# A change to a kernel

A Trainium2 kernel in raw Bass. Each change is traced through the code before it is run; then its result is given, and at the end why.

## The inputs

From the reference program:

~~~python
kernel_name = 'mk_gps_d1_gnn_r32_9f9d51'
~~~

The reference program's inputs, by name, type and shape:

~~~text
x: float32 [625, 512]
src: int32 [10000]
dst: int32 [10000]
edge_attr_8: float32 [10000, 8]
edge_attr_8_n2: float32 [10000, 8]
L0_gnn_Wqkv: float32 [512, 1536]
L0_gnn_bqkv: float32 [1536]
L0_gnn_Wo: float32 [512, 512]
L0_gnn_bo: float32 [512]
L0_gnn_ln1_g: float32 [512]
L0_gnn_ln1_b: float32 [512]
L0_gnn_W1: float32 [512, 2048]
L0_gnn_b1: float32 [2048]
L0_gnn_W2: float32 [2048, 512]
L0_gnn_b2: float32 [512]
L0_gnn_ln2_g: float32 [512]
L0_gnn_ln2_b: float32 [512]
L0_mix_ln1_g: float32 [2, 512]
L0_mix_ln1_b: float32 [2, 512]
L0_mix_ln2_g: float32 [2, 512]
L0_mix_ln2_b: float32 [2, 512]
L0_mix_Wq: float32 [2, 512, 512]
L0_mix_bq: float32 [2, 512]
L0_mix_Wk: float32 [2, 512, 512]
L0_mix_bk: float32 [2, 512]
L0_mix_Wv: float32 [2, 512, 512]
L0_mix_bv: float32 [2, 512]
L0_mix_Wo: float32 [2, 512, 512]
L0_mix_bo: float32 [2, 512]
L0_mix_proj: float32 [2, 256, 64]
L0_mix_W1: float32 [2, 512, 2048]
L0_mix_b1: float32 [2, 2048]
L0_mix_W2: float32 [2, 2048, 512]
L0_mix_b2: float32 [2, 512]
L0_ffn_gate_w: float32 [512, 16]
L0_ffn_gate_b: float32 [16]
L0_ffn_shared_w1: float32 [512, 768]
L0_ffn_shared_b1: float32 [768]
L0_ffn_shared_w2: float32 [384, 512]
L0_ffn_shared_b2: float32 [512]
L0_ffn_shared_act: float32 [5]
L0_ffn_expert_w1: float32 [16, 512, 768]
L0_ffn_expert_b1: float32 [16, 768]
L0_ffn_expert_w2: float32 [16, 384, 512]
L0_ffn_expert_b2: float32 [16, 512]
L0_ffn_expert_act: float32 [16, 5]
~~~

## The kernel

This version passes the check below. Parts that the changes do not touch are left out, as marked.

~~~python
from contextlib import ExitStack
import concourse.bass as bass
from concourse import mybir
# ... lines 4 to 9 stand in the diff
AX_X = mybir.AxisListType.X
RMAX = bass.bass_isa.ReduceOp.max
P, T = 125, 5
N = P * T
D, KD = 512, 4
H, DH = 8, 64
FF, FM = 2048, 16
NF = 256
NE, NI, KI = 16, 384, 3
LAYERS = 3
GNN = 2
EDGES = 10000
EB = EDGES // P
EG = 4
PAIRS = N * N
# ... lines 25 to 36 stand in the diff
        self.banks, self.filled, self.drained, self.at = banks, filled, drained, {}
    def add(self, job):
        assert job not in self.at, job
        self.at[job] = len(self.at)
# ... lines 41 to 43 left out
    def count(self, job):
        return self.at[job] + 1
def columns(c):
    t0, t1 = CHUNKS[c]
    return t0 * P, t1 * P
def gps_layer(nc, A, out):
    ctx = ExitStack()
# ... lines 51 to 56 stand in the diff
        slot_in = nc.dram_tensor("slot_in", (BLOCKS * BLOCK, D), F32, kind="Internal").ap()
        slot_out = nc.dram_tensor("slot_out", (BLOCKS * BLOCK, D), F32, kind="Internal").ap()
# ... lines 59 to 74 stand in the diff
        spare = sb("spare", [P, 1])
        CTX = sb("CTX", [128, 2, 2, DH + 1])
# ... lines 77 to 102 left out
        before = sb("before", [P, EB])
# ... lines 104 to 106 left out
        pairmax = sb("pairmax", [P, 4, 2])
        negmax = sb("negmax", [P, 4])
# ... lines 109 to 114 stand in the diff
        CTXT = YTFREE[0:DH + 1, 2 * N:2 * N + 2 * NF].rearrange("p (s n) -> p s n", s=2)
# ... lines 116 to 122 stand in the diff
        QPT = [TRB[:, s * 1250:(s + 1) * 1250] for s in range(2)]
        O = Z
        XAGAIN = QK[0:P].rearrange("p a k n -> p (a k n)")[:, 0:T * D].rearrange("p (t d) -> p t d", t=T)
        QT, KT = QK[:, 0], QK[:, 1]
        PAIRW = [ARENA[0:P, s * 5000:(s + 1) * 5000].rearrange("p (s h) -> p s h", h=H) for s in range(2)]
        QODD = YT
        AGG = ZB[:, 0:KD * N].rearrange("p (k n) -> p k n", k=KD)
        TS = [EXPB[0:P, s * 625:(s + 1) * 625] for s in range(4)]
        PT = [TRB[0:P, s * 625:(s + 1) * 625].rearrange("p (s d) -> p s d", s=T) for s in range(2)]
        NEG = [TRB[0:P, 1250 + s * 625:1250 + (s + 1) * 625] for s in range(2)]
# ... lines 133 to 139 stand in the diff
        RA = Ring(banks[0:4], act_filled, act_drained)
        RV = Ring(banks[4:8], vec_filled, vec_drained)
        vec_step, act_step, pool_step = sem("vec_step"), sem("act_step"), sem("pool_step")
        x_loaded, rows_loaded, rowb_loaded, rowb_again = sem("x_loaded"), sem("rows_loaded"), sem("rowb_loaded"), sem("rowb_again")
        edges_loaded, attrs_loaded = sem("edges_loaded"), sem("attrs_loaded")
        proj_loaded = sem("proj_loaded")
        consts_ready, zero_ready = sem("consts_ready"), sem("zero_ready")
        table_zeroed, slots_zeroed = sem("table_zeroed"), sem("slots_zeroed")
        w_loaded = [sem(f"w_loaded{i}") for i in range(WSLOTS)]
        var_ready, std_ready, xn_ready, z_ready = sem("var_ready"), sem("std_ready"), sem("xn_ready"), sem("z_ready")
        resid_ready = sem("resid_ready")
        squares_ready = sem("squares_ready")
        kmax_part, kdiag_ready, kbias_ready, qbias_ready = sem("kmax_part"), sem("kdiag_ready"), sem("kbias_ready"), sem("qbias_ready")
        kexp_done, kcol_ready, kp_ready = sem("kexp_done"), sem("kcol_ready"), sem("kp_ready")
        edge_attr_ready, edge_max_part, edge_max_all = sem("edge_attr_ready"), sem("edge_max_part"), sem("edge_max_all")
        edge_sub_ready, edge_exp_ready, edge_parts_ready, idx_ready = sem("edge_sub_ready"), sem("edge_exp_ready"), sem("edge_parts_ready"), sem("idx_ready")
# ... lines 156 to 161 stand in the diff
        SW1 = WFREE[:, 0:KD * 2 * NI].rearrange("p (k n) -> p k n", k=KD)
        GATEW = WFREE[:, 3072:3136].rearrange("p (k e) -> p k e", k=KD)
# ... lines 164 to 225 left out
        chunk_last = {}
# ... lines 227 to 234 left out
        def col(name, L, k):
            c = col_at[name, L] + k
# ... lines 237 to 242 stand in the diff
        @block.tensor
        def _(pe):
            seen = {}
            def wait(s, n):
                if seen.get(s.name, 0) < n:
                    pe.wait_ge(s, n)
                    seen[s.name] = n
            def bank_for(ring, job):
                n = ring.add(job)
                if n >= 4:
                    wait(ring.drained, n - 3)
# ... lines 254 to 261 stand in the diff
                        ring = RV if k % 2 == 0 else RA
                        b = bank_for(ring, (tag, L, c, k))
                        for t in range(t0, t1):
# ... lines 265 to 278 stand in the diff
            b = bank_for(RV, ("cols",))
            pe.transpose(b[:, 0:n_cols], VROWS[0:n_cols, :], ident[0:n_cols, 0:n_cols]).then_inc(vec_filled, 1)
# ... lines 281 to 284 left out
            ins.then_inc(vec_filled, 1)
            def edge_group(g):
                b = bank_for(RV, ("keys", g))
                wait(edge_exp_ready, 1)
                for j in range(EG):
                    ins = pe.transpose(b[0:P, j * P:(j + 1) * P], key[:, g * EG + j:g * EG + j + 1].to_broadcast([P, P]),
                                       ident[0:P, 0:P])
                ins.then_inc(vec_filled, 1)
            def edge_sums(g):
                b = bank_for(RV, ("sums", g))
                ready(RV, ("keys", g))
                wait(edge_parts_ready, 1)
                for j in range(EG):
                    ins = pe.matmul(b[0:P, j * 3 * H:(j + 1) * 3 * H], SAME[g % 2][:, j, :],
                                    EAP[:, g * EG + j].rearrange("p c h -> p (c h)"), start=True, stop=True)
                ins.then_inc(vec_filled, 1)
            for L in range(LAYERS):
# ... lines 302 to 324 stand in the diff
                    ready(RV, ("q", L, KD - 1, 1))
                    def features(tag, x, hp, t):
                        b = bank_for(RA, (tag, L, hp, t))
                        pe.matmul(b[0:P, :], x[:, hp, t * P:(t + 1) * P], PROJ[:, L % 2, :, :].rearrange("p c m -> p (c m)"),
                                  start=True, stop=True).then_inc(act_filled, 1)
                    def context(h):
# ... lines 331 to 333 left out
                        ins.then_inc(vec_filled, 1)
# ... lines 335 to 341 left out
                    def attend(h):
                        ready(RV, ("qt", L, h, 2))
                        ready(RV, ("ctx", L, h))
                        for c in range(2):
                            n0, n1 = columns(c)
# ... lines 347 to 362 left out
                    for q in range(2):
                        for c in range(2):
                            n0, n1 = columns(c)
# ... lines 366 to 407 left out
                else:
# ... lines 409 to 411 left out
                    def scores(i):
                        dt, h = divmod(i, H)
                        for c in range(2):
                            n0, n1 = columns(c)
# ... lines 416 to 426 left out
                    def gather_messages(i):
# ... lines 428 to 433 left out
                        ins.then_inc(act_filled, 1)
                    for i in range(T * H + 4):
                        if i < T * H:
                            scores(i)
                        if 0 <= i - 3 < T * H:
                            probs_turned(i - 3)
# ... lines 440 to 490 stand in the diff
                for k in range(KD):
                    ins = pe.matmul(b[0:P, t * NE:(t + 1) * NE], YT[:, k, t * P:(t + 1) * P], GATEW[:, k, :],
                                    start=(k == 0), stop=(k == KD - 1))
            ins.then_inc(vec_filled, 1)
# ... lines 495 to 568 left out
        def _(sp):
            x_rows = A["x"].rearrange("(t p) d -> p t d", p=P)
            sp.dma_start(Z, x_rows).then_inc(x_loaded, 16)
            for group, prefix, names in (("mix", "L0_mix_", ("ln1_g", "ln1_b", "bq", "bk", "ln2_g", "ln2_b", "b1")),
                                         ("gnn", "L0_gnn_", ("ln1_g", "ln1_b", "bq", "bk", "ln2_g", "ln2_b", "b1"))):
                for name in names:
# ... lines 575 to 584 left out
                    sp.dma_start(VROWS[r0:r0 + v.shape[0], :], v).then_inc(rows_loaded, 16)
            for c in range(2):
                sp.dma_start(PROJR[:, :, :, c, :], A["L0_mix_proj"].rearrange("l (a p) d -> p l a d", p=128)).then_inc(proj_loaded, 16)
            for row0, v in ((0, A["L0_ffn_expert_act"]), (NE, A["L0_ffn_shared_act"].unsqueeze(0))):
                sp.dma_start(PRM[row0:row0 + v.shape[0], 0:5], v).then_inc(prm_in, 16)
            def load_chunk(c):
                L, j = divmod(c, WPER)
                mixed = L != GNN
                if j < 3:
                    src = (A["L0_mix_" + ("Wq", "Wk", "Wv")[j]][L] if mixed
# ... lines 595 to 618 stand in the diff
            sp.dma_start(SW2, A["L0_ffn_shared_w2"].rearrange("(k p) n -> p k n", p=128)).then_inc(ffn_w_loaded, 16)
            sp.dma_start(SB1, A["L0_ffn_shared_b1"].partition_broadcast(P)).then_inc(ffn_b_loaded, 16)
            sp.dma_start(SB2, A["L0_ffn_shared_b2"].partition_broadcast(P)).then_inc(ffn_b_loaded, 16)
            sp.dma_start(GATEB, A["L0_ffn_gate_b"].partition_broadcast(P)).then_inc(ffn_b_loaded, 16)
            sp.wait_ge(prm_stored, 16)
            sp.dma_start(SACT, act_table[NE].partition_broadcast(P)).then_inc(ffn_b_loaded, 16)
# ... lines 625 to 649 left out
        def _(pool):
# ... lines 651 to 675 left out
            for b in range(BLOCKS):
                pool.dma_start(slot_in[b * BLOCK:(b + 1) * BLOCK, :], zero[:, 0:D]).then_inc(slots_zeroed, 16)
# ... lines 678 to 681 left out
            for j in range(EB):
                pool.indirect_dma_start(out=pair_table[:, :], out_offset=bass.IndirectOffsetOnAxis(ap=idx[:, j:j + 1], axis=0),
                                        in_=VC[:, j, :], in_offset=None, compute_op=ALU.add).then_inc(scattered, 16)
# ... lines 685 to 691 stand in the diff
            load_pairs(1)
            for i in range(T * H):
                pool.wait_ge(rden_ready, i + 1)
# ... lines 695 to 701 stand in the diff
            pool.wait_ge(pool_step, 8)
# ... lines 703 to 731 left out
        def _(act):
            seen = {}
            steps = [0]
            def wait(s, n):
                if seen.get(s.name, 0) < n:
                    act.wait_ge(s, n)
                    seen[s.name] = n
            drained = [0]
            def fill_of(job):
                assert RA.at[job] == drained[0], (job, drained[0])
                drained[0] += 1
                wait(act_filled, RA.count(job))
                return RA.bank(job)
# ... lines 745 to 750 stand in the diff
                    for k in (1, 3):
                        b = fill_of((tag, L, c, k))
                        if tag == "y1":
                            g, bb = col("ln1_g", L, k), col("ln1_b", L, k)
                        elif tag == "y2":
# ... lines 756 to 775 stand in the diff
                    wait(vec_drained, RV.count(("q", L, KD - 1, 1)))
                    nc.scalar.activation(SQQ, QT, ACT.Square).then_inc(squares_ready, 1)
                    for hp in range(H // 2):
# ... lines 779 to 784 stand in the diff
                        for t in range(T):
                            b = fill_of(("qd", L, hp, t))
# ... lines 787 to 790 left out
                            ins.then_inc(act_drained, 1)
# ... lines 792 to 799 left out
                    for h in range(H):
# ... lines 801 to 804 left out
                        for c in range(2):
# ... lines 806 to 811 stand in the diff
                    nc.scalar.copy(QODD[64:128, :, :], QT[64:128, :, :]).then_inc(act_step, 1)
                    wait(act_step, 1)
                    nc.scalar.activation(QT[64:128, :, :], KT[64:128, :, :], ACT.Copy, scale=0.0).then_inc(queries_apart, 1)
                    for i in range(T * H + 4):
# ... lines 816 to 820 left out
                        if 0 <= i - 3 < T * H:
                            j = i - 3
                            for q, (s0, s1) in enumerate(((0, 4), (4, 5))):
                                b = fill_of(("pt", j, q))
                                if j >= 2:
                                    wait(act_filled, RA.count(("agg", j - 2)))
                                nc.scalar.copy(PT[j % 2][:, s0:s1, :], b[0:P, 0:(s1 - s0) * P].rearrange("p (s d) -> p s d", d=P))\
                                    .then_inc(act_drained, 1)
                        if 0 <= i - 4 < T * H:
                            j = i - 4
                            dt, h = divmod(j, H)
# ... lines 832 to 837 stand in the diff
                from_column_form("y2", L)
                for f in range(FM):
                    if L == 0 and f == 0:
# ... lines 841 to 843 left out
                        nc.scalar.activation(PRMT[:, 0:2], PRMT[:, 2:4], ACT.Ln, bias=1.0).then_inc(prm_step_a, 1)
                        wait(prm_done, 1)
# ... lines 846 to 856 stand in the diff
            nc.scalar.activation(LOGIT, LOGIT, ACT.Exp).then_inc(gate_exp, 1)
            for t in range(T):
                s = t % 2
                wait(sgate_ready, t + 1)
                nc.scalar.activation(SIG[s][0:P], GC[s][0:P], ACT.Sigmoid, scale=SACT[:, 0:1]).then_inc(ssig_ready, 1)
                b = fill_of(("st", t))
                if t >= 2:
                    wait(vec_filled, RV.count(("so", t - 2)))
                nc.scalar.copy(TET[s].rearrange("p (k n) -> p k n", k=KI)[:, :, 0:P], b[:, 0:KI * P].rearrange("p (k n) -> p k n", k=KI))\
                    .then_inc(act_drained, 1)
# ... lines 867 to 895 left out
        def _(dve):
            seen = {}
            steps = [0]
            drained = [0]
            V = nc.vector
            def wait(s, n):
                if seen.get(s.name, 0) < n:
                    dve.wait_ge(s, n)
                    seen[s.name] = n
# ... lines 905 to 908 left out
            def fill_of(job):
                assert RV.at[job] == drained[0], (job, drained[0])
                drained[0] += 1
                wait(vec_filled, RV.count(job))
                return RV.bank(job)
            def stats(src, t):
                then(V.bn_stats(st[:, t, :], src[:, t, :]))
                return V.bn_aggr(mv[:, t, :], st[:, t, :])
# ... lines 917 to 927 left out
            def from_column_form(tag, L):
                for c in range(2):
                    n0, n1 = columns(c)
                    for k in (0, 2):
                        b = fill_of((tag, L, c, k))
                        if tag in ("y1", "y2"):
                            name = "ln1" if tag == "y1" else "ln2"
                            V.tensor_scalar(YT[:, k, n0:n1], b[:, 0:n1 - n0], col(name + "_g", L, k), col(name + "_b", L, k),
# ... lines 936 to 941 stand in the diff
            V.memset(halves[:, :, :], 0.0).then_inc(vec_step, 1)
            V.memset(V1[:, :, :, DH:DH + 1], 1.0).then_inc(vec_step, 1)
            steps[0] = 4
            dve.wait_ge(vec_step, 4)
            for h in range(H):
                r0 = DH * (h % 2)
                V.memset(halves[r0:r0 + DH, h // 2, h:h + 1], 0.5).then_inc(vec_step, 1)
# ... lines 949 to 959 left out
            c0 = col_at["bk", 0]
# ... lines 961 to 964 left out
            def edge_same(g):
                b = fill_of(("keys", g))
                rows = b[0:P, 0:EG * P].rearrange("p (j q) -> p j q", j=EG)
                V.tensor_tensor(SAME[g % 2], rows, key[:, g * EG:(g + 1) * EG].unsqueeze(2).to_broadcast([P, EG, P]),
                                ALU.is_equal).then_inc(vec_drained, 1)
                wait(vec_drained, drained[0])
                then(V.tensor_tensor(SAMEL[g % 2], SAME[g % 2], lower[:, :].unsqueeze(1).to_broadcast([P, EG, P]), ALU.mult))
                V.tensor_reduce(before[:, g * EG:(g + 1) * EG], SAMEL[g % 2], AX_X, ALU.add).then_inc(vec_step, 1)
                steps[0] += 1
            def edge_take(g):
                b = fill_of(("sums", g))
                V.tensor_reduce(VC[:, g * EG:(g + 1) * EG, :], b[0:P, 0:EG * 3 * H].rearrange("p (j c h) -> p j h c", j=EG, c=3),
                                AX_X, ALU.add).then_inc(vec_drained, 1)
            for L in range(LAYERS):
                src = MX if L == 1 else XN
# ... lines 980 to 984 left out
                dst = XN if L == GNN else MX
# ... lines 986 to 989 left out
                resid = V.tensor_tensor(dst[:, :, :], src[:, :, :], ROWB[:, L % 2, 1, :].unsqueeze(1).to_broadcast([P, T, D]), ALU.add)
                resid.then_inc(vec_step, 1)
# ... lines 992 to 1007 stand in the diff
                    steps[0] += 1
                    then(V.tensor_copy(srcf[:, :], src_i[:, :]))
                    then(V.scalar_tensor_tensor(out=key[:, :], in0=key[:, :], scalar=float(N), in1=srcf[:, :], op0=ALU.mult, op1=ALU.add))
# ... lines 1011 to 1013 left out
                if L != GNN:
                    for h in range(H):
                        wait(act_drained, RA.count(("kd", L, h // 2, T - 1)))
                        V.tensor_reduce(KM[:, h:h + 1], KP[:, h, :, :], mybir.AxisListType.XY, ALU.max).then_inc(kmax_part, 1)
                    for q in range(2):
                        for c in range(2):
                            n0, n1 = columns(c)
# ... lines 1021 to 1024 left out
                    def q_max(hp):
                        for t in range(T):
                            job = ("qd", L, hp, t)
# ... lines 1028 to 1051 left out
                    for h in range(H):
# ... lines 1053 to 1066 left out
                        b = fill_of(("ctx", L, h))
                        V.tensor_copy(CTX[:, h % 2, :, :], b[:, 0:2 * (DH + 1)].rearrange("p (m e) -> p m e", m=2)).then_inc(vec_drained, 1)
                        if h % 2 and h + 1 < H:
# ... lines 1070 to 1075 stand in the diff
                    V.memset(QODD[0:64, :, :], 0.0).then_inc(queries_apart, 1)
                    for i in range(T * H + 2):
                        if i < T * H:
# ... lines 1079 to 1085 left out
                            for c in range(2):
                                n0, n1 = columns(c)
                                b = fill_of(("s", i, c))
                                V.tensor_tensor_reduce(out=TS[i % 4][:, n0:n1], in0=b[0:P, 0:n1 - n0], in1=NEG[dt % 2][:, n0:n1],
                                                       scale=1.0, scalar=-3e38, op0=ALU.add, op1=ALU.max,
# ... lines 1091 to 1095 left out
                        if 0 <= i - 1 < T * H:
# ... lines 1097 to 1099 left out
                            V.tensor_tensor_reduce(out=TS[j % 4], in0=TS[j % 4], in1=PAIRW[dt % 2][:, :, h], scale=1.0, scalar=0.0,
                                                   op0=ALU.mult, op1=ALU.add, accum_out=den[:, j % 4:j % 4 + 1]).then_inc(p_ready, 1)
# ... lines 1102 to 1107 stand in the diff
                for t in range(T):
                    b = fill_of(("x1", L, t))
                    V.tensor_tensor(dst[:, t, :], b[0:P, :], dst[:, t, :], ALU.add).then_inc(vec_drained, 1)
                    wait(vec_drained, drained[0])
                    ins = stats(dst, t)
                ins.then_inc(var_ready, 1)
# ... lines 1114 to 1124 left out
                resid_step = steps[0]
# ... lines 1126 to 1133 left out
                if L == 0:
# ... lines 1135 to 1137 left out
                    wait(edge_exp_ready, 1)
                    then(V.tensor_copy(EAP[:, :, 0, :], EA[:, :, :]))
# ... lines 1140 to 1150 stand in the diff
                                                op0=ALU.mult, op1=ALU.add))
                    then(V.tensor_tensor(srcf[:, :], srcf[:, :], before[:, :], ALU.mult))
# ... lines 1153 to 1167 stand in the diff
            V.tensor_scalar(THRESH, COUNT[:, 0:5], float(BLOCK), None, ALU.mult).then_inc(vec_step, 1)
            steps[0] += 1
# ... lines 1170 to 1302 left out
~~~

## The check

Each version is built for the chip and then run in the instruction-level simulator with its race detector on. The run must end, and the outputs must be finite and agree with the reference within bounds. A version can fail by a data race, a semaphore race, a deadlock, NaN or inf, wrong values, a read of memory that it has not written, or a refusal by the build. The simulator fills memory that was never written with NaN and refuses most reads of bytes that still belong to an earlier tile. The race detector takes semaphore waits and drains, with what follows from them, as order. Queue order serves between TensorE's matmuls and transposes, except in the row-tile case below; on another engine it does not order a compute instruction's write after an earlier compute instruction's read, whatever the distance. It also counts as data races, when nothing orders them, two engines on one PSUM bank and 32-partition quadrant, reads included; two matmuls from different row tiles of one tiling mode into one bank and quadrant; and two Pool instructions in which different Q7 cores both read or both write the same 16 partitions, the cores being counted from each operand's start partition. A wait on an engine's compute instruction covers its earlier compute instructions. Most reads of SBUF or PSUM bytes last written under another tensor's name are refused, padding included.

## Change 1, to the kernel above

~~~diff
--- before.py
+++ after.py
@@ -4,6 +4,7 @@
 ALU = mybir.AluOpType
 ACT = mybir.ActivationFunctionType
 F32 = mybir.dt.float32
+F32R = mybir.dt.float32r
 I32 = mybir.dt.int32
 U32 = mybir.dt.uint32
 BF16 = mybir.dt.bfloat16
@@ -25,12 +26,13 @@
 BLOCK = 128
 BLOCKS = (2 * N + NE * (BLOCK - 1)) // BLOCK
 CHUNKS = [(0, 3), (3, 5)]
+SPANS = [(0, N // 2 + 2, 0), (N // 2 + 1, N // 2, 1)]
 QK_NORM = float(DH) ** -0.25
 GNN_SCALE = float(D) ** -0.5
 EPS_LN = 1e-5
 EPS_RF = 1e-4
 MASK = -1e30
-WSLOTS = 6
+WSLOTS = 3
 WPER = 12
 class Ring:
     def __init__(self, banks, filled, drained):
@@ -51,6 +53,12 @@
     with ctx:
         def sb(name, shape, dt=F32):
             return ctx.enter_context(nc.sbuf_tensor(name, shape, dt))
+        offset = {}
+        def placed(name, shape):
+            offset[name] = -(-nc.sbuf_base // 32) * 32
+            return ctx.enter_context(nc.sbuf_tensor(name, shape, F32))
+        def also(name, shape, at, skip=0):
+            return nc.alloc_sbuf_tensor_at(name, shape, F32R, offset=offset[at] + 4 * skip)
         def sem(name):
             return ctx.enter_context(nc.semaphore(name))
         pair_table = nc.dram_tensor("pair_table", (PAIRS + 128, H), F32, kind="Internal").ap()
@@ -59,16 +67,16 @@
         act_table = nc.dram_tensor("act_table", (NE + 1, 8), F32, kind="Internal").ap()
         XN = sb("XN", [P, T, D])
         MX = sb("MX", [P, T, D])
-        ZB = sb("ZB", [128, T * D])
+        ZB = placed("ZB", [128, T * D])
         Z = ZB[0:P, :].rearrange("p (t d) -> p t d", t=T)
-        YT = sb("YT", [128, KD, N])
+        YT = placed("YT", [128, KD, N])
         QK = sb("QK", [128, 2, KD, N])
         V1 = sb("V1", [P, T, H, DH + 1])
-        ARENA = sb("ARENA", [128, 10240])
-        W = sb("W", [128, WSLOTS, KD * 512])
+        ARENA = placed("ARENA", [128, 10240])
+        W = placed("W", [128, 2 * WSLOTS, KD * 512])
         ROWB = sb("ROWB", [P, 2, 3, D])
         EXPB = sb("EXPB", [128, 2560])
-        TRB = sb("TRB", [128, 2 * 1250])
+        TRB = placed("TRB", [128, 2 * 1250])
         PROJ = sb("PROJ", [128, 2, 2, NF])
         KMA = sb("KMA", [P, H])
         spare_i = sb("spare_i", [P, 1], I32)
@@ -109,6 +117,11 @@
         den = sb("den", [P, 4])
         rden = sb("rden", [P, 4])
         neg1 = sb("neg1", [P, 1])
+        WLOW = also("WLOW", [128, WSLOTS, KD, 512], "W")
+        WHIGH = also("WHIGH", [128, WSLOTS, KD, 512], "W", WSLOTS * KD * 512)
+        YLOW, YHIGH = also("YLOW", [128, KD, N], "YT"), also("YHIGH", [128, KD, N], "TRB")
+        AGGLOW, AGGHIGH = also("AGGLOW", [128, KD, N], "ZB"), also("AGGHIGH", [128, KD, N], "YT")
+        HTLOW, HTHIGH = also("HTLOW", [128, 8, N], "ARENA"), also("HTHIGH", [128, 8, N], "ARENA", 8 * N)
         YTFREE = YT[:, :, :].rearrange("p k n -> p (k n)")
         OCOL = YTFREE[0:DH + 1, 0:2 * N].rearrange("p (s n) -> p s n", s=2)
         DGT = OCOL[0:H, :, :]
@@ -116,7 +129,7 @@
         PROJR = EXPB[:, 0:512].rearrange("p (l a c d) -> p l a c d", l=2, a=2, c=2)
         VROWS = EXPB[:, 512:640]
         KP = ARENA[0:P, :].rearrange("p (h t m) -> p h t m", h=H, t=T)
-        HT = ARENA[:, 0:FM * N].rearrange("p (f n) -> p f n", f=FM)
+        HT = ARENA[:, 0:8 * N].rearrange("p (f n) -> p f n", f=8)
         SQQ = ZB[:, 0:KD * N].rearrange("p (k n) -> p k n", k=KD)
         SQK = EXPB[:, 0:KD * N].rearrange("p (k n) -> p k n", k=KD)
         QP = EXPB[0:P, :].rearrange("p (c t m) -> p c t m", c=2, t=T)
@@ -133,7 +146,8 @@
         SAME = [EXPB[0:P, s * 250:(s + 1) * 250].bitcast(BF16).rearrange("p (j q) -> p j q", j=EG) for s in range(2)]
         EAP = EXPB[0:P, 500:500 + 960].bitcast(BF16).rearrange("p (j c h) -> p j c h", j=EB, c=3)
         EAR = EXPB[0:P, 1460:1460 + 640].rearrange("p (j h) -> p j h", j=EB)
-        SAMEL = [TRB[0:P, s * 500:(s + 1) * 500].rearrange("p (j q) -> p j q", j=EG) for s in range(2)]
+        SAMEL = [QK[0:P].rearrange("p a k n -> p (a k n)")[:, T * D + s * 500:T * D + (s + 1) * 500]
+                 .rearrange("p (j q) -> p j q", j=EG) for s in range(2)]
         banks = [ctx.enter_context(nc.psum_tensor(f"bank{i}", [128, 512], F32)) for i in range(8)]
         act_filled, act_drained = sem("act_filled"), sem("act_drained")
         vec_filled, vec_drained = sem("vec_filled"), sem("vec_drained")
@@ -156,6 +170,8 @@
         scattered = sem("scattered")
         pairw_loaded = [sem(f"pairw_loaded{i}") for i in range(2)]
         smax_ready, sexp_done, p_ready = sem("smax_ready"), sem("sexp_done"), sem("p_ready")
+        w_high, w_low, col_high, col_low = sem("w_high"), sem("w_low"), sem("col_high"), sem("col_low")
+        hid_high, hid_low, agg_high, agg_low = sem("hid_high"), sem("hid_low"), sem("agg_high"), sem("agg_low")
         queries_apart, rden_ready, p_scaled, proj_zeroed = sem("queries_apart"), sem("rden_ready"), sem("p_scaled"), sem("proj_zeroed")
         x_again = sem("x_again")
         WFREE = W[:, :, :].rearrange("p s n -> p (s n)")
@@ -237,6 +253,11 @@
             return COLS[:, c:c + 1]
         def weight(chunk):
             return W[:, chunk % WSLOTS, :].rearrange("p (k n) -> p k n", k=KD)
+        def high_low(x_high, x_low, y_high, y_low):
+            return ((x_high, y_high), (x_high, y_low), (x_low, y_high))
+        def col_form(tag, L):
+            return 3 * L + ("y1", "oT", "y2").index(tag)
+        W1_AT, W2_AT = (4, 5, 7, 9), (6, 8, 10, 11)
         def pair_columns(L, t):
             return t * P, (t + 1) * P
         block = ctx.enter_context(nc.Block())
@@ -254,8 +275,8 @@
                 return ring.bank(job)
             def ready(ring, job):
                 wait(ring.drained, ring.count(job))
-            def chunk_loaded(c):
-                wait(w_loaded[c % WSLOTS], 16 * (c // WSLOTS + 1))
+            def chunk_ready(c):
+                wait(w_low, c + 1)
             def transposes(tag, L, src):
                 for c, (t0, t1) in enumerate(CHUNKS):
                     for k in range(KD):
@@ -265,14 +286,24 @@
                             ins = pe.transpose(b[:, (t - t0) * P:(t - t0 + 1) * P],
                                                src[:, t, k * 128:(k + 1) * 128], ident[0:P, 0:P])
                         ins.then_inc(ring.filled, 1)
-            def column_form_ready(tag, L):
-                ready(RV, (tag, L, 1, 2))
-                ready(RA, (tag, L, 1, 3))
-            def rows_product(ring, job, chunk, t, x=YT):
+            def column_form_ready(tag, L, c):
+                wait(col_low, 2 * col_form(tag, L) + c + 1)
+            def rows_product(job, chunk, t, high=YHIGH, low=YLOW):
+                b = bank_for(RV, job)
+                w = chunk % WSLOTS
+                for k in range(KD):
+                    for i, (X, Wp) in enumerate(high_low(high, low, WHIGH, WLOW)):
+                        ins = pe.matmul(b[0:P, :], X[:, k, t * P:(t + 1) * P], Wp[:, w, k, :],
+                                        start=(k == 0 and i == 0), stop=(k == KD - 1 and i == 2))
+                ins.then_inc(RV.filled, 1)
+            def columns_product(ring, job, chunk, m, c):
                 b = bank_for(ring, job)
+                n0, n, _ = SPANS[c]
+                w = chunk % WSLOTS
                 for k in range(KD):
-                    ins = pe.matmul(b[0:P, :], x[:, k, t * P:(t + 1) * P], weight(chunk)[:, k, :],
-                                    start=(k == 0), stop=(k == KD - 1))
+                    for i, (Wp, X) in enumerate(high_low(WHIGH, WLOW, YHIGH, YLOW)):
+                        ins = pe.matmul(b[:, 0:n], Wp[:, w, k, m * 128:(m + 1) * 128], X[:, k, n0:n0 + n],
+                                        start=(k == 0 and i == 0), stop=(k == KD - 1 and i == 2))
                 ins.then_inc(ring.filled, 1)
             wait(consts_ready, 1)
             wait(rows_loaded, 16 * 14)
@@ -302,23 +333,16 @@
                 c0 = WPER * L
                 wait(z_ready, 10 * L + 5)
                 transposes("y1", L, Z)
-                column_form_ready("y1", L)
-                chunk_loaded(c0)
-                chunk_loaded(c0 + 1)
-                for m in range(KD):
-                    for c in range(2):
-                        n0, n1 = columns(c)
-                        for ring, job, ch in ((RV, ("q", L, m, c), c0), (RA, ("k", L, m, c), c0 + 1)):
-                            b = bank_for(ring, job)
-                            for k in range(KD):
-                                ins = pe.matmul(b[:, 0:n1 - n0], weight(ch)[:, k, m * 128:(m + 1) * 128],
-                                                YT[:, k, n0:n1], start=(k == 0), stop=(k == KD - 1))
-                            ins.then_inc(ring.filled, 1)
-                chunk_last[c0] = (RV, ("q", L, KD - 1, 1))
-                chunk_last[c0 + 1] = (RA, ("k", L, KD - 1, 1))
-                chunk_loaded(c0 + 2)
+                for ring, name, ch in ((RV, "q", c0), (RA, "k", c0 + 1)):
+                    chunk_ready(ch)
+                    for m in range(KD):
+                        for c in range(2):
+                            column_form_ready("y1", L, c)
+                            columns_product(ring, (name, L, m, c), ch, m, c)
+                    chunk_last[ch] = (ring, (name, L, KD - 1, 1))
+                chunk_ready(c0 + 2)
                 for t in range(T):
-                    rows_product(RV, ("v", L, t), c0 + 2, t)
+                    rows_product(("v", L, t), c0 + 2, t)
                 chunk_last[c0 + 2] = (RV, ("v", L, T - 1))
                 if L != GNN:
                     ready(RA, ("k", L, KD - 1, 1))
@@ -440,51 +464,55 @@
                         if 0 <= i - 4 < T * H:
                             gather_messages(i - 4)
                     ready(RA, ("agg", T * H - 1))
-                X = YT
+                chunk_ready(c0 + 3)
                 if L != GNN:
                     transposes("oT", L, O)
-                    column_form_ready("oT", L)
+                    for t in range(T):
+                        column_form_ready("oT", L, 0 if t < CHUNKS[0][1] else 1)
+                        rows_product(("x1", L, t), c0 + 3, t)
                 else:
-                    X = AGG
-                chunk_loaded(c0 + 3)
-                for t in range(T):
-                    rows_product(RV, ("x1", L, t), c0 + 3, t, X)
+                    for t in range(T):
+                        wait(agg_low, 1 if t < T - 1 else 2)
+                        rows_product(("x1", L, t), c0 + 3, t, AGGHIGH, AGGLOW)
                 chunk_last[c0 + 3] = (RV, ("x1", L, T - 1))
                 wait(z_ready, 10 * L + 10)
                 transposes("y2", L, Z)
-                column_form_ready("y2", L)
-                for f in range(FM):
-                    ch = c0 + 4 + f // 4
-                    chunk_loaded(ch)
-                    for c in range(2):
-                        n0, n1 = columns(c)
-                        b = bank_for(RA, ("h", L, f, c))
-                        for k in range(KD):
-                            ins = pe.matmul(b[:, 0:n1 - n0], weight(ch)[:, k, (f % 4) * 128:(f % 4 + 1) * 128],
-                                            YT[:, k, n0:n1], start=(k == 0), stop=(k == KD - 1))
-                        ins.then_inc(act_filled, 1)
-                    chunk_last[ch] = (RA, ("h", L, f, 1))
-                    if L == 0:
-                        for g in range(5 * f // 4, 5 * (f + 1) // 4):
-                            edge_group(g)
-                            if g:
-                                edge_sums(g - 1)
-                if L == 0:
-                    edge_sums(EB // EG - 1)
-                for g in range(4):
-                    chunk_loaded(c0 + 8 + g)
-                for t in range(T):
-                    b = bank_for(RV, ("x2", L, t))
-                    ready(RA, ("h", L, FM - 1, 1))
-                    for f in range(FM):
-                        ins = pe.matmul(b[0:P, :], HT[:, f, t * P:(t + 1) * P], weight(c0 + 8 + f // 4)[:, f % 4, :],
-                                        start=(f == 0), stop=(f == FM - 1))
-                    ins.then_inc(vec_filled, 1)
-                for g in range(4):
-                    chunk_last[c0 + 8 + g] = (RV, ("x2", L, T - 1))
+                def mlp_in(g):
+                    ch = c0 + W1_AT[g]
+                    chunk_ready(ch)
+                    for f in range(4 * g, 4 * g + 4):
+                        for c in range(2):
+                            column_form_ready("y2", L, c)
+                            columns_product(RA, ("h", L, f, c), ch, f % 4, c)
+                        if L == 0:
+                            for e in range(5 * f // 4, 5 * (f + 1) // 4):
+                                edge_group(e)
+                                if e:
+                                    edge_sums(e - 1)
+                    if L == 0 and g == 3:
+                        edge_sums(EB // EG - 1)
+                    chunk_last[ch] = (RA, ("h", L, 4 * g + 3, 1))
+                def mlp_out(g):
+                    ch = c0 + W2_AT[g]
+                    chunk_ready(ch)
+                    for t in range(T):
+                        b = bank_for(RV, ("x2", L, g, t))
+                        wait(hid_low, FM * L + 4 * g + 4)
+                        for f in range(4 * g, 4 * g + 4):
+                            for i, (X, Wp) in enumerate(high_low(HTHIGH, HTLOW, WHIGH, WLOW)):
+                                ins = pe.matmul(b[0:P, :], X[:, f % 8, t * P:(t + 1) * P], Wp[:, ch % WSLOTS, f % 4, :],
+                                                start=(f % 4 == 0 and i == 0), stop=(f % 4 == 3 and i == 2))
+                        ins.then_inc(vec_filled, 1)
+                    chunk_last[ch] = (RV, ("x2", L, g, T - 1))
+                mlp_in(0)
+                for g in range(1, 4):
+                    mlp_in(g)
+                    mlp_out(g - 1)
+                mlp_out(3)
             wait(z_ready, 5 * (2 * LAYERS + 1))
             transposes("yf", 0, Z)
-            column_form_ready("yf", 0)
+            ready(RV, ("yf", 0, 1, 2))
+            ready(RA, ("yf", 0, 1, 3))
             wait(ffn_w_loaded, 16 * 3)
             b = bank_for(RV, ("gate",))
             for t in range(T):
@@ -595,24 +623,26 @@
                            else A["L0_gnn_Wqkv"][:, j * D:(j + 1) * D])
                 elif j == 3:
                     src = A["L0_mix_Wo"][L] if mixed else A["L0_gnn_Wo"]
-                elif j < 8:
-                    src = (A["L0_mix_W1"][L] if mixed else A["L0_gnn_W1"])[:, (j - 4) * 512:(j - 3) * 512]
+                elif j in W1_AT:
+                    g = W1_AT.index(j)
+                    src = (A["L0_mix_W1"][L] if mixed else A["L0_gnn_W1"])[:, g * 512:(g + 1) * 512]
                 else:
-                    src = (A["L0_mix_W2"][L] if mixed else A["L0_gnn_W2"])[(j - 8) * 512:(j - 7) * 512, :]
+                    g = W2_AT.index(j)
+                    src = (A["L0_mix_W2"][L] if mixed else A["L0_gnn_W2"])[g * 512:(g + 1) * 512, :]
                 if c >= WSLOTS:
                     ring, job = chunk_last[c - WSLOTS]
                     sp.wait_ge(ring.filled, ring.count(job))
                 sp.dma_start(weight(c), src.rearrange("(k p) n -> p k n", p=128)).then_inc(w_loaded[c % WSLOTS], 16)
             for c in range(WPER * LAYERS):
                 load_chunk(c)
-                if c == WPER + 5:
-                    sp.wait_ge(vec_drained, RV.count(("x2", 0, T - 1)))
+                if c == WPER + 2:
+                    sp.wait_ge(vec_drained, RV.count(("x2", 0, 3, T - 1)))
                     for j, v in enumerate((A["L0_gnn_bqkv"][2 * D:3 * D], A["L0_gnn_bo"], A["L0_gnn_b2"])):
                         sp.dma_start(ROWB[:, 0, j, :], v.partition_broadcast(P)).then_inc(rowb_again, 16)
-                if c == WPER * GNN + 8:
+                if c == WPER * GNN + 5:
                     sp.wait_ge(vec_filled, RV.count(("s", T * H - 1, 1)))
                     sp.dma_start(XAGAIN, x_rows).then_inc(x_again, 16)
-            ring, job = chunk_last[WPER * GNN + 7]
+            ring, job = chunk_last[WPER * GNN + 10]
             sp.wait_ge(ring.filled, ring.count(job))
             sp.dma_start(SW1, A["L0_ffn_shared_w1"].rearrange("(k p) n -> p k n", p=128)).then_inc(ffn_w_loaded, 16)
             sp.dma_start(GATEW, A["L0_ffn_gate_w"].rearrange("(k p) n -> p k n", p=128)).then_inc(ffn_w_loaded, 16)
@@ -685,7 +715,7 @@
                 pool.wait_ge(scattered, 16 * (j + 1))
             def load_pairs(dt):
                 if dt == 0:
-                    pool.wait_ge(vec_filled, RV.count(("x2", 1, T - 1)))
+                    pool.wait_ge(vec_filled, RV.count(("x2", 1, 3, T - 1)))
                 pool.dma_start(PAIRW[dt % 2], pair_table[dt * P * N:(dt + 1) * P * N, :].rearrange("(p s) h -> p s h", p=P))\
                     .then_inc(pairw_loaded[dt % 2], 16)
             load_pairs(0)
@@ -695,7 +725,7 @@
                 nc.gpsimd.tensor_scalar(TS[i % 4], TS[i % 4], rden[:, i % 4:i % 4 + 1], 1.0, ALU.mult, ALU.mult).then_inc(p_scaled, 1)
                 if (i + 1) % H == 0 and (i + 1) // H + 1 < T:
                     load_pairs((i + 1) // H + 1)
-            pool.wait_ge(vec_drained, RV.count(("x2", 1, T - 1)))
+            pool.wait_ge(vec_drained, RV.count(("x2", 1, 3, T - 1)))
             nc.gpsimd.iota(COUNT_I, pattern=[[1, BLOCKS]], base=0, channel_multiplier=0).then_inc(count_ready, 1)
             nc.gpsimd.memset(UPPER, 1.0).then_inc(pool_step, 1)
             nc.gpsimd.memset(ONESP, 1.0).then_inc(pool_step, 1)
@@ -745,6 +775,9 @@
             def std(n):
                 wait(var_ready, n + 1)
                 nc.scalar.activation(sd[:, :], mv[:, :, 1], ACT.Sqrt, bias=eps_ln[0:P, :]).then_inc(std_ready, 1)
+            def high_part(c):
+                wait(w_loaded[c % WSLOTS], 16 * (c // WSLOTS + 1))
+                nc.scalar.copy(WHIGH[:, c % WSLOTS, :, :], weight(c)).then_inc(w_high, 1)
             def from_column_form(tag, L):
                 for c in range(2):
                     n0, n1 = columns(c)
@@ -756,20 +789,28 @@
                             g, bb = col("ln2_g", L, k), col("ln2_b", L, k)
                         else:
                             g, bb = 1.0, 0.0
-                        nc.scalar.activation(YT[:, k, n0:n1], b[:, 0:n1 - n0], ACT.Identity, bias=bb, scale=g)\
-                            .then_inc(act_drained, 1)
+                        ins = nc.scalar.activation(YT[:, k, n0:n1], b[:, 0:n1 - n0], ACT.Identity, bias=bb, scale=g)
+                        if tag != "yf":
+                            ins = nc.scalar.activation(YHIGH[:, k, n0:n1], b[:, 0:n1 - n0], ACT.Identity, bias=bb, scale=g)
+                        ins.then_inc(act_drained, 1)
+                    if tag != "yf":
+                        wait(vec_drained, RV.count((tag, L, c, 2)))
+                        nc.scalar.copy(YHIGH[:, 0::2, n0:n1], YT[:, 0::2, n0:n1]).then_inc(col_high, 1)
             std(0)
             wait(vec_drained, RV.count(("cols",)))
             for L in range(LAYERS):
                 std(2 * L + 1)
                 from_column_form("y1", L)
+                for c in range(WPER * L + (1 if L else 0), WPER * L + 3):
+                    high_part(c)
                 for m in range(KD):
                     for c in range(2):
-                        n0, n1 = columns(c)
+                        n0, n, skip = SPANS[c]
                         b = fill_of(("k", L, m, c))
                         wait(kcol_ready, 1)
-                        nc.scalar.activation(KT[:, m, n0:n1], b[:, 0:n1 - n0], ACT.Identity, bias=col("bk", L, m),
+                        nc.scalar.activation(KT[:, m, n0 + skip:n0 + n], b[:, skip:n], ACT.Identity, bias=col("bk", L, m),
                                              scale=QK_NORM if L != GNN else 1.0).then_inc(act_drained, 1)
+                high_part(WPER * L + 3)
                 if L != GNN:
                     wait(act_drained, RA.count(("k", L, KD - 1, 1)))
                     nc.scalar.activation(SQK, KT, ACT.Square).then_inc(squares_ready, 1)
@@ -779,6 +820,7 @@
                         for t in range(T):
                             b = fill_of(("kd", L, hp, t))
                             nc.scalar.copy(KP[:, 2 * hp:2 * hp + 2, t, :], b[0:P, :].rearrange("p (c m) -> p c m", c=2)).then_inc(act_drained, 1)
+                    high_part(WPER * L + 4)
                     def q_exp(hp):
                         if hp:
                             wait(vec_filled, RV.count(("qt", L, 2 * hp - 1, 2)))
@@ -806,6 +848,8 @@
                             n0, n1 = columns(c)
                             b = fill_of(("ocol", L, h, c))
                             nc.scalar.copy(OCOL[:, h % 2, n0:n1], b[0:DH + 1, 0:n1 - n0]).then_inc(act_drained, 1)
+                        if h == 2:
+                            high_part(WPER * L + 5)
                 else:
                     wait(vec_filled, RV.count(("v", L, T - 1)))
                     wait(vec_drained, RV.count(("q", L, KD - 1, 1)))
@@ -832,6 +876,13 @@
                             b = fill_of(("agg", j))
                             r0 = DH * (h % 2)
                             nc.scalar.copy(AGG[r0:r0 + DH, h // 2, dt * P:(dt + 1) * P], b[r0:r0 + DH, 0:P]).then_inc(act_drained, 1)
+                        if i in (4, 12):
+                            high_part(WPER * L + (4 if i == 4 else 5))
+                        for j, t0, t1 in ((T * H - 2, 0, T - 1), (T * H - 1, T - 1, T)):
+                            if i - 4 == j:
+                                wait(vec_filled, RV.count(("s", T * H - 1, 1)))
+                                wait(act_drained, RA.count(("agg", T * H - 1 if t1 == T else (T - 1) * H - 1)))
+                                nc.scalar.copy(AGGHIGH[:, :, t0 * P:t1 * P], AGG[:, :, t0 * P:t1 * P]).then_inc(agg_high, 1)
                 if L != GNN:
                     from_column_form("oT", L)
                 std(2 * L + 2)
@@ -846,11 +897,17 @@
                         act.dma_start(act_table[:, :], PRM[:, :]).then_inc(prm_stored, 16)
                         wait(edge_sub_ready, 1)
                         nc.scalar.activation(EA[:, :, :], EA[:, :, :], ACT.Exp).then_inc(edge_exp_ready, 1)
+                    for c in {2: (6,), 8: (7, 8), 10: (9,), 12: (10,), 14: (11,)}.get(f, ()):
+                        high_part(WPER * L + c)
                     for c in range(2):
-                        n0, n1 = columns(c)
+                        n0, n, skip = SPANS[c]
                         b = fill_of(("h", L, f, c))
-                        nc.scalar.activation(HT[:, f, n0:n1], b[:, 0:n1 - n0], ACT.Gelu, bias=col("b1", L, f))\
+                        nc.scalar.activation(HT[:, f % 8, n0 + skip:n0 + n], b[:, skip:n], ACT.Gelu, bias=col("b1", L, f))\
                             .then_inc(act_drained, 1)
+                    wait(act_drained, drained[0])
+                    nc.scalar.copy(HTHIGH[:, f % 8, :], HT[:, f % 8, :]).then_inc(hid_high, 1)
+                if L + 1 < LAYERS:
+                    high_part(WPER * (L + 1))
             std(2 * LAYERS + 1)
             from_column_form("yf", 0)
             wait(logits_ready, 1)
@@ -936,6 +993,16 @@
                                             ALU.mult, ALU.add).then_inc(vec_drained, 1)
                         else:
                             V.tensor_copy(YT[:, k, n0:n1], b[:, 0:n1 - n0]).then_inc(vec_drained, 1)
+                if tag != "yf":
+                    for c in range(2):
+                        n0, n1 = columns(c)
+                        wait(col_high, 2 * col_form(tag, L) + c + 1)
+                        V.tensor_tensor(YLOW[:, :, n0:n1], YT[:, :, n0:n1], YHIGH[:, :, n0:n1].bitcast(F32), ALU.subtract)\
+                            .then_inc(col_low, 1)
+            def low_part(c):
+                wait(w_high, c + 1)
+                V.tensor_tensor(WLOW[:, c % WSLOTS, :, :], weight(c), WHIGH[:, c % WSLOTS, :, :].bitcast(F32), ALU.subtract)\
+                    .then_inc(w_low, 1)
             V.memset(eps_ln[:, :], EPS_LN).then_inc(vec_step, 1)
             V.memset(neg1[:, :], -1.0).then_inc(vec_step, 1)
             V.memset(PROJ[:, :, :, :], 0.0).then_inc(proj_zeroed, 1)
@@ -992,16 +1059,20 @@
                 steps[0] += 1
                 resid_step = steps[0]
                 from_column_form("y1", L)
+                for c in range(WPER * L + (1 if L else 0), WPER * L + 2):
+                    low_part(c)
                 for m in range(KD):
                     for c in range(2):
-                        n0, n1 = columns(c)
+                        n0, n, skip = SPANS[c]
                         b = fill_of(("q", L, m, c))
-                        V.tensor_scalar(QT[:, m, n0:n1], b[:, 0:n1 - n0], col("bq", L, m), QK_NORM if L != GNN else GNN_SCALE,
+                        V.tensor_scalar(QT[:, m, n0 + skip:n0 + n], b[:, skip:n], col("bq", L, m), QK_NORM if L != GNN else GNN_SCALE,
                                         ALU.add, ALU.mult).then_inc(vec_drained, 1)
+                low_part(WPER * L + 2)
                 for t in range(T):
                     b = fill_of(("v", L, t))
                     V.tensor_tensor(V1[:, t, :, 0:DH], b[0:P, :].rearrange("p (h d) -> p h d", h=H),
                                     ROWB[:, L % 2, 0, :].rearrange("p (h d) -> p h d", h=H), ALU.add).then_inc(vec_drained, 1)
+                low_part(WPER * L + 3)
                 if L == 0:
                     wait(edges_loaded, 32)
                     V.tensor_copy(key[:, :], dst_i[:, :]).then_inc(vec_step, 1)
@@ -1070,6 +1141,8 @@
                             for g in range(h + 1, h + 3):
                                 wait(kexp_done, H * L + g + 1)
                                 V.tensor_scalar(KP[:, g, :, :], KP[:, g, :, :], EPS_RF, None, ALU.add).then_inc(kp_ready, 1)
+                        if h in (2, 4):
+                            low_part(WPER * L + (4 if h == 2 else 5))
                     take_o(H - 1)
                 else:
                     wait(vec_filled, RV.count(("v", L, T - 1)))
@@ -1102,6 +1175,12 @@
                             wait(p_ready, j + 1)
                             then(V.tensor_scalar(rden[:, j % 4:j % 4 + 1], den[:, j % 4:j % 4 + 1], 1e-37, None, ALU.max))
                             V.reciprocal(rden[:, j % 4:j % 4 + 1], rden[:, j % 4:j % 4 + 1]).then_inc(rden_ready, 1)
+                        if i in (6, 14):
+                            low_part(WPER * L + (4 if i == 6 else 5))
+                    for j, t0, t1 in ((0, 0, T - 1), (1, T - 1, T)):
+                        wait(agg_high, j + 1)
+                        V.tensor_tensor(AGGLOW[:, :, t0 * P:t1 * P], AGG[:, :, t0 * P:t1 * P], AGGHIGH[:, :, t0 * P:t1 * P].bitcast(F32),
+                                        ALU.subtract).then_inc(agg_low, 1)
                 if L != GNN:
                     from_column_form("oT", L)
                 dve.wait_ge(vec_step, resid_step)
@@ -1140,11 +1219,7 @@
                     then(V.tensor_tensor(EAR, EA[:, :, :], EAP[:, :, 0, :], ALU.subtract))
                     then(V.tensor_copy(EAP[:, :, 1, :], EAR))
                     V.tensor_tensor(EAP[:, :, 2, :], EAR, EAP[:, :, 1, :], ALU.subtract).then_inc(edge_parts_ready, 1)
-                    for g in range(EB // EG):
-                        edge_same(g)
-                        if g:
-                            edge_take(g - 1)
-                    edge_take(EB // EG - 1)
+                def scatter_rows():
                     dve.wait_ge(vec_step, steps[0])
                     then(V.tensor_scalar(before[:, :], before[:, :], 1.0, None, ALU.min))
                     then(V.scalar_tensor_tensor(out=srcf[:, :], in0=key[:, :], scalar=-1.0, in1=spare[:, 0:1].to_broadcast([P, EB]),
@@ -1153,15 +1228,40 @@
                     then(V.tensor_tensor(srcf[:, :], srcf[:, :], key[:, :], ALU.add))
                     wait(vec_drained, drained[0])
                     V.tensor_copy(idx[:, :], srcf[:, :]).then_inc(idx_ready, 1)
-                dve.wait_ge(vec_step, resid_step)
-                for t in range(T):
-                    b = fill_of(("x2", L, t))
-                    V.tensor_tensor(dst[:, t, :], b[0:P, :], dst[:, t, :], ALU.add).then_inc(vec_drained, 1)
-                    if L != 1:
-                        wait(vec_drained, drained[0])
-                        ins = stats(dst, t)
-                if L != 1:
-                    ins.then_inc(var_ready, 1)
+                def take_x2(g):
+                    for t in range(T):
+                        b = fill_of(("x2", L, g, t))
+                        if g:
+                            wait(vec_drained, RV.count(("x2", L, g - 1, t)))
+                        else:
+                            dve.wait_ge(vec_step, resid_step)
+                        V.tensor_tensor(dst[:, t, :], b[0:P, :], dst[:, t, :], ALU.add).then_inc(vec_drained, 1)
+                        if g == 3 and L != 1:
+                            wait(vec_drained, drained[0])
+                            ins = stats(dst, t)
+                    if g == 3 and L != 1:
+                        ins.then_inc(var_ready, 1)
+                for f in range(FM):
+                    if f in (8, 12):
+                        take_x2(f // 4 - 2)
+                    for c in {2: (6,), 8: (8,), 10: (9,), 12: (10,), 14: (11,)}.get(f, ()):
+                        low_part(WPER * L + c)
+                    if L == 0:
+                        for g in range(5 * f // 4, 5 * (f + 1) // 4):
+                            edge_same(g)
+                            if g:
+                                edge_take(g - 1)
+                        if f == FM - 1:
+                            edge_take(EB // EG - 1)
+                            scatter_rows()
+                    wait(hid_high, FM * L + f + 1)
+                    V.tensor_tensor(HTLOW[:, f % 8, :], HT[:, f % 8, :], HTHIGH[:, f % 8, :].bitcast(F32), ALU.subtract).then_inc(hid_low, 1)
+                    if f == 7:
+                        low_part(WPER * L + 7)
+                take_x2(2)
+                if L + 1 < LAYERS:
+                    low_part(WPER * (L + 1))
+                take_x2(3)
             normalize(2 * LAYERS + 1, XN, Z, z_ready)
             wait(count_ready, 1)
             then(V.tensor_copy(COUNT, COUNT_I))
~~~

### Trace

1. Inventory, in diff order.
 - Header: adds `F32R` and `SPANS = [(0, 314, 0), (313, 312, 1)]`; `WSLOTS` goes 6 to 3.
 - `placed`/`also`: float32r names laid over W, YT, TRB, ZB and ARENA.
 - W becomes `[128, 2 * WSLOTS, KD * 512]`, still 6 slots of 2048. WLOW/WHIGH, YLOW/YHIGH, AGGLOW/AGGHIGH, HTLOW/HTHIGH are new. HT shrinks to 8 rows. SAMEL moves from TRB to QK.
 - Eight semaphores: w_high/low, col_high/low, hid_high/low, agg_high/low. `col_form`, `high_low`, `W1_AT`, `W2_AT` are new.
 - PE: products become three float32r passes; q then k; the MLP is split into `mlp_in(g)`/`mlp_out(g)`.
 - SP: chunk order, ROWB and XAGAIN moments, the wait before SW1. Pool: x2 job names.
 - ACT: `high_part`, YHIGH, HTHIGH and AGGHIGH copies. DVE: `low_part`, the low subtractions, `take_x2(g)`, edge work spread over f.

2. Sizes. WLOW covers W slots 0..2 and WHIGH slots 3..5 (skip 3*4*512 = 6144; 12288 in all). YHIGH is 4*625 = 2500 floats, exactly TRB. HTLOW and HTHIGH take 5000 each of ARENA's 10240. AGGLOW takes 2500 of ZB's 2560. SAMEL ends at 2560 + 1000 = 3560 of QK's 5000. W and TRB do not grow. All fit.

3. Spans. c=0 writes columns 0..313; c=1 reads `b[:, 1:312]`, 311 wide, into 314..624. KT, QT and HT are covered once, and the two moving counts, 314 and 312, are even. The Trainium skill does not say what counts float32r needs.

4. Names and producers. WHIGH is written by `nc.scalar.copy(WHIGH[...], weight(c))`, WLOW by the DVE subtraction into the bytes of `weight(c)`, and PE reads only WHIGH and WLOW. The same holds for HTHIGH/HTLOW and AGGHIGH/AGGLOW, and for YHIGH/YLOW except that rows k = 1, 3 of YHIGH are written by `nc.scalar.activation` from the bank and that for "yf" PE reads YT. Each name is written before PE reads it, gated by w_low, col_low, hid_low or agg_low.

5. Could WHIGH slot c%3 be overwritten while PE still reads chunk c-3? `high_part` waits `w_loaded[c % WSLOTS]`, and SP issues that DMA only after `sp.wait_ge(ring.filled, ring.count(job))` for chunk c-3. That chain orders the ACT write after the matmuls.

6. Does the order of w_high match `wait(w_high, c + 1)`? ACT in layer 0: 0,1,2 before k, 3 after k, 4 after kd, 5 at h==2, 6 at f=2, 7 and 8 at f=8, 9 at f=10, 10 at f=12, 11 at f=14, 12 at the end. DVE: 0,1, then 2, 3, 4, 5, 6 at f=2, 7 after f=7, 8, 9, 10, 11, 12. Both ascend by one, and the layers with L>0 start at 12L+1. Counts agree.

7. Is there a cycle through the 3 slots in the MLP? High 8 at f=8 needs chunk 5, whose last job is (h,7,1); ACT has drained f≤7 by then. High 9 at f=10 needs chunk 6, done before `mlp_in(2)`. High 10 at f=12 needs chunk 7, done at (h,11,1). High 11 needs chunk 8, done before `mlp_in(3)`. PE's out(0) needs w_low 7, given by DVE at f=2, while `take_x2(0)` comes at f=8. No cycle here.

8. HT reuse: f=8 overwrites row 0, read by `mlp_out(0)`. ACT waits the fill of ("h", L, 8, c), which PE issues after `mlp_out(0)`; the skill's TensorE page states that matmuls complete in program order. f=12 follows `mlp_out(1)` likewise.

9. RV order in layer 0: PE gives keys/sums for f 0..7, x2 group 0, f 8..11, x2 group 1, f 12..15 with the last sums, then groups 2 and 3. DVE takes x2 at f 8 and 12 before those rows' edges, and groups 2 and 3 at the end. The `RV.at[job] == drained[0]` assertions hold.

10. AGGHIGH lies over YT, which held QODD. ACT first does `wait(vec_filled, RV.count(("s", T * H - 1, 1)))`, so the last score matmul has ended. The j=38 copy takes columns 0..499 after agg 31; the j=39 copy takes 500..624. agg_high reaches 2, and PE waits agg_low 1 and 2. Closed.

11. The column-form counters. `col_form` is `3 * L + ("y1", "oT", "y2").index(tag)`, so it assumes three forms in every layer. ACT increments `col_high` once per c per call with tag other than "yf".
 - L=0: y1 gives 1,2; oT 3,4; y2 5,6. DVE waits 2*0+c+1, 2*1+c+1, 2*2+c+1: 1,2 / 3,4 / 5,6. They match.
 - L=1: 7..12 given, 7..12 waited for.
 - L=2, y1: 13,14 given; col_form = 6, so the wait is for 13,14.
 - L=2, oT: skipped, because ACT and DVE both say `if L != GNN:` before `from_column_form("oT", L)` and GNN = 2. The AGG path increments agg_high and agg_low instead.
 - L=2, y2: ACT gives 15 and 16. col_form = 3*2+2 = 8, so DVE waits `wait(col_high, 2 * col_form(tag, L) + c + 1)` for 17, then 18.

12. Could something else raise col_high to 17? Its one `then_inc` is the copy of YHIGH in `from_column_form`, and the only later call is "yf", guarded by `if tag != "yf"`. The semaphore is new in this diff, so an unchanged line cannot increment it. It stops at 16 on every schedule.

13. Consequence: in layer 2 DVE blocks at y2 with c=0, and col_low stays at 14. PE, in `mlp_in(0)`, waits `column_form_ready("y2", 2, 0)` for 2*8+1 = 17. ACT waits for ("h", 2, 0, 0), which PE never issues. All three stand still, and the run cannot end.

14. The remaining tail: SW1 covers W floats 0..3071, slots 0 and 1, behind chunk 34, with chunk 33 finished before it; this is sound. SW2's place is on a left-out line.

15. Weighing: slot reuse, in-place low parts and ring orders close in the traced places. The count of column forms in the GNN layer does not: 16 increments against a wait for 17, on every schedule. A refusal of a float32r operand at build would come earlier, but no printed line shows one. The forecast is a hang in layer 2 before its MLP.

Verdict before the run: it deadlocks (chance of passing: 2 in 100).

### Result

The version deadlocked.

~~~text
DeadlockException: Deadlock detected!
simulate(): machine quiescent with 29 timeline(s) still parked — deadlock:
  core 0 I-4337: parked on SemWait { wait: SyncWait { sync_type: semaphore, id: 150, ant_name: Some("col_low"), wait_mode: sem_ge_imm, wait_value: Some(17), wait_reg: None }, receive_overhead_ns: 12 }
  core 0 I-5493: parked on SemWait { wait: SyncWait { sync_type: semaphore, id: 100, ant_name: Some("act_filled"), wait_mode: sem_ge_imm, wait_value: Some(360), wait_reg: None }, receive_overhead_ns: 0 }
  core 0 I-6262: parked on SemWait { wait: SyncWait { sync_type: semaphore, id: 172, ant_name: Some("routed"), wait_mode: sem_ge_imm, wait_value: Some(1), wait_reg: None }, receive_overhead_ns: 8 }
  core 0 I-7582: parked on SemWait { wait: SyncWait { sync_type: semaphore, id: 100, ant_name: Some("act_filled"), wait_mode: sem_ge_imm, wait_value: Some(353), wait_reg: None }, receive_overhead_ns: 8 }
[cut]
~~~

## Trying a fix

Steps 11 to 13 found this: `col_form` counts an "oT" form that layer 2 skips, so TensorE parks on `col_low` 17 after 14. The two `act_filled` waits likely follow from it; the rest is cut. Numbering that layer "y1", "y2" there mends all users at once.

~~~diff
--- before.py
+++ after.py
@@ -257,5 +257,5 @@
             return ((x_high, y_high), (x_high, y_low), (x_low, y_high))
         def col_form(tag, L):
-            return 3 * L + ("y1", "oT", "y2").index(tag)
+            return 3 * L + (("y1", "y2") if L == GNN else ("y1", "oT", "y2")).index(tag)
         W1_AT, W2_AT = (4, 5, 7, 9), (6, 8, 10, 11)
         def pair_columns(L, t):
~~~

Layer 2's "y2" becomes form 7, so VectorE waits for `col_high` 15 and 16 and TensorE for `col_low` 15 and 16, all of which are supplied. Layers 0 and 1 keep their numbers, and no space changes. The risk is a second fault hidden by the hang: the layer 2 MLP and the tail over W, where `SW1` follows chunk 34 and left-out lines place other tensors. The printed orders there hold. Chance of passing: 77 in 100.

The patched version passed the check.

The run confirms the cause: with the GNN forms numbered 6 and 7 the check passes, so no second fault shows in the simulator; the patched version was not run on a chip. The patch cures the fault: it corrects the count waited for, adds no wait and gives up no overlap or part of the change. A running count of column forms on VectorE and TensorE would also have served.

## Why change 1 failed

A wait for at least a count ends only once the increments add up to that count. The rule comes from the code, and the Trainium skill's page on debugging hangs lists unsatisfiable semaphore waits as a cause of hangs, so a chip would hang too (not run).

Before the change, `ready(RV, (tag, L, 1, 2))` and its RA twin took their counts from the rings, where a form that a layer skips is never added.

The trace in hindsight. Steps 11 to 13 decide the case and hold. Step 12 matters because it excludes every other source of the missing increments.

Step 3 left open what counts float32r needs, and step 15 a refused operand. The failing version reached simulation, so the build accepted it, and the patched version passed the check.

Step 14 left SW2's place to unprinted lines; that pass covers it in the simulator only.

To carry over. When a change replaces job-based waits with a computed count on one semaphore, tally the increments in each kind of layer, above all one that skips a stage, against every value waited for.
